# A change to a kernel

A Trainium2 kernel in Tile for eight cores. Each change is traced through the code before it is run; then its result is given, and at the end why.

## The inputs

From the reference program:

~~~python
kernel_name = 'mk_xattn_ffn_d1_seqx_r8_83caf0'
~~~

The reference program's inputs, by name, type and shape, before any split over the cores:

~~~text
x: bfloat16 [32, 64, 512]
ctx_4096: bfloat16 [32, 64, 512]
L0_xattn_Wq: bfloat16 [512, 64]
L0_xattn_Wk: bfloat16 [512, 64]
L0_xattn_Wv: bfloat16 [512, 64]
L0_xattn_Wo: bfloat16 [64, 512]
L0_xattn_bo: bfloat16 [64]
L0_xattn_g: bfloat16 [1, 64, 1]
L0_ffn_U_top: bfloat16 [512, 64]
L0_ffn_S_top: bfloat16 [64]
L0_ffn_Vh_top: bfloat16 [64, 512]
L0_ffn_U_tail: bfloat16 [512, 448]
L0_ffn_S_tail: bfloat16 [448]
L0_ffn_Vh_tail: bfloat16 [448, 512]
L0_ffn_U_tail_r: bfloat16 [512, 4]
L0_ffn_S_tail_r: bfloat16 [4]
L0_ffn_Vh_tail_r: bfloat16 [4, 512]
L0_ffn_alpha: bfloat16 [64]
L0_ffn_beta: bfloat16 [64]
L0_ffn_D: bfloat16 [4]
L0_ffn_R: bfloat16 [4, 4]
L0_ffn_bias: bfloat16 [512]
~~~

## The kernel

This version passes the check below.

~~~python
import concourse.bass as bass
import concourse.tile as tile
from concourse import mybir
from concourse.libnrt import PhysicalAddress
from concourse.replica_groups import get_dma_mask_from_physical, logical_to_physical_core_id
BF = mybir.dt.bfloat16
F32 = mybir.dt.float32
AF = mybir.ActivationFunctionType
ALU = mybir.AluOpType
AX = mybir.AxisListType
ET = mybir.EngineType
ALL = ("core_a", "core_b", "hbm")
def input_shard_spec():
    return {
        "x": (ALL, None, None),
        "ctx_4096": (ALL, None, None),
        "L0_ffn_U_top": (ALL, None),
        "L0_ffn_U_tail": (ALL, None),
        "L0_ffn_U_tail_r": (ALL, None),
    }
def kernel(tc: tile.TileContext, ins: dict, outs: list) -> None:
    nc = tc.nc
    out = outs[0]
    I = {k.replace("L0_xattn_", "").replace("L0_ffn_", ""): v for k, v in ins.items()}
    with (
        nc.allow_low_precision("bf16 intermediates"),
        nc.allow_non_contiguous_dma("small parameter vectors"),
        tc.tile_pool(name="per", bufs=1) as per,
        tc.tile_pool(name="wk", bufs=2) as wkp,
        tc.tile_pool(name="lg", bufs=2, space=bass.MemoryType.PSUM) as lgp,
        tc.tile_pool(name="acc", bufs=2, space=bass.MemoryType.PSUM) as accp,
        tc.tile_pool(name="atp", bufs=1, space=bass.MemoryType.PSUM) as atp,
        tc.tile_pool(name="smp", bufs=1, space=bass.MemoryType.PSUM) as smp,
        tc.manual_schedule(),
    ):
        def T(name, shape, dt=BF):
            return per.tile(shape, dt, name=name)
        def acc(dt=F32, n=512):
            return accp.tile([128, n], dt, name="acc" if dt == F32 else "accb", tag="acc")
        V_, S_, G_, A_, P_ = nc.vector, nc.sync, nc.gpsimd, nc.scalar, nc.tensor
        ctx = [T(f"ctx{P}", [128, 512]) for P in range(2)]
        xin = [T(f"xin{P}", [128, 512]) for P in range(2)]
        wk, wq, wv = (T(n, [128, 4, 64]) for n in ("wk", "wq", "wv"))
        wo = T("wo", [64, 512])
        V = T("V", [128, 4, 512])
        U = T("U", [64, 512])
        Vr = T("Vr", [4, 512])
        Rm = T("Rm", [4, 4])
        sS = T("sS", [128, 4])
        sab = T("sab", [64, 2])
        sr = T("sr", [4, 2])
        g_bc = T("g_bc", [128, 64])
        bo_r = T("bo_r", [1, 64])
        bias_bc = T("bias_bc", [128, 512])
        def pair(t, P):
            return t[2 * P:2 * P + 2, :, :].rearrange("b c n -> (b c) n")
        def rows(w):
            return w[:, :].rearrange("(j p) c -> p j c", p=128)
        ident = T("ident", [128, 128])
        sel2 = T("sel2", [128, 2])
        ones = T("ones", [128, 1])
        one_r = T("one_r", [1, 128])
        c512 = T("c512", [128, 128])
        mhalf = T("mhalf", [128, 8], F32)
        wobd = T("wobd", [128, 4, 2, 64])
        Gbd = T("Gbd", [128, 8, 128])
        warm = T("warm", [128, 512])
        UrT = T("UrT", [4, 64])
        sums = smp.tile([128, 512], F32, name="sums")
        V_.memset(warm[:], 0.0)
        V_.memset(ones[:], 1.0)
        V_.memset(one_r[:], 1.0)
        V_.memset(sel2[:], 0.0)
        V_.memset(sel2[0:64, 0:1], 1.0)
        V_.memset(sel2[64:128, 1:2], 1.0)
        V_.memset(mhalf[:], -0.5)
        V_.memset(c512[:], 1.0 / 512)
        V_.memset(wobd[:], 0.0)
        V_.memset(Gbd[:], 0.0)
        G_.memset(ident[:], 0.0)
        G_.affine_select(out=ident[:], in_=ident[:], compare_op=ALU.not_equal, fill=1.0, base=0, pattern=[[-1, 128]], channel_multiplier=1)
        S_.dma_start(out=wk[:], in_=rows(I["Wk"]))
        A_.dma_start(out=ctx[0][:], in_=pair(I["ctx_4096"], 0))
        S_.dma_start(out=xin[0][:], in_=pair(I["x"], 0))
        A_.dma_start(out=wq[:], in_=rows(I["Wq"]))
        S_.dma_start(out=xin[1][:], in_=pair(I["x"], 1))
        A_.dma_start(out=wo[:], in_=I["Wo"][:, :])
        S_.dma_start(out=wv[:], in_=rows(I["Wv"]))
        A_.dma_start(out=ctx[1][:], in_=pair(I["ctx_4096"], 1))
        G_.dma_start(out=sS[0:64, 0:1], in_=I["S_top"][:].unsqueeze(1))
        G_.dma_start(out=sab[:, 0:1], in_=I["alpha"][:].unsqueeze(1))
        G_.dma_start(out=sab[:, 1:2], in_=I["beta"][:].unsqueeze(1))
        G_.dma_start(out=sS[64:128, 0:1], in_=I["S_tail"][0:64].unsqueeze(1))
        G_.dma_start(out=sS[:, 1:4], in_=I["S_tail"][64:448].rearrange("(j p) -> p j", p=128))
        S_.dma_start(out=U[:, 0:64], in_=I["U_top"][:, :])
        S_.dma_start(out=U[:, 64:512], in_=I["U_tail"][:, :])
        S_.dma_start(out=V[:, 1:4, :], in_=I["Vh_tail"][64:448, :].rearrange("(j p) n -> p j n", p=128))
        S_.dma_start(out=V[0:64, 0, :], in_=I["Vh_top"][:, :])
        S_.dma_start(out=V[64:128, 0, :], in_=I["Vh_tail"][0:64, :])
        S_.dma_start(out=sr[:, 0:1], in_=I["S_tail_r"][:].unsqueeze(1))
        S_.dma_start(out=sr[:, 1:2], in_=I["D"][:].unsqueeze(1))
        S_.dma_start(out=Rm[:], in_=I["R"][:, :])
        S_.dma_start(out=UrT[:], in_=I["U_tail_r"][:, :].rearrange("o r -> r o"))
        S_.dma_start(out=Vr[:], in_=I["Vh_tail_r"][:, :])
        S_.dma_start(out=bo_r[:], in_=I["bo"][:].unsqueeze(0))
        S_.dma_start(out=g_bc[:], in_=I["g"][0, :, 0].partition_broadcast(128))
        S_.dma_start(out=bias_bc[:], in_=I["bias"][:].partition_broadcast(128))
        xn = [T(f"xn{P}", [128, 512]) for P in range(2)]
        xc = [T(f"xc{P}", [128, 512]) for P in range(2)]
        xb = [T(f"xb{P}", [128, 512]) for P in range(2)]
        mv = T("mv", [128, 2, 2], F32)
        vpe = T("vpe", [128, 2], F32)
        rstd1 = T("rstd1", [128, 2], F32)
        def ln1_stats(P):
            st = wkp.tile([128, 6], F32, name="st")
            V_.bn_stats(out=st[:], in_=xin[P][:])
            V_.bn_aggr(out=mv[:, P, :], in_=st[:])
            V_.tensor_scalar(vpe[:, P:P + 1], mv[:, P, 1:2], 1e-5, None, op0=ALU.add)
            G_.tensor_tensor(rstd1[:, P:P + 1], vpe[:, P:P + 1], mhalf[:, 0:1], op=ALU.pow)
        def ln1_apply(P):
            V_.tensor_scalar(xn[P][:], xin[P][:], mv[:, P, 0:1], rstd1[:, P:P + 1], op0=ALU.subtract, op1=ALU.mult)
        def x_side(P):
            G_.tensor_scalar(xc[P][:], xin[P][:], mv[:, P, 0:1], None, op0=ALU.subtract)
            G_.tensor_tensor(xb[P][:], xin[P][:], bias_bc[:], op=ALU.add)
        def transpose_dup(w, name):
            ps = acc(BF)
            for j in range(4):
                for d in range(2):
                    P_.transpose(ps[64 * d:64 * d + 64, j * 128:(j + 1) * 128], w[:, j, :], ident[:])
            t = T(name, [128, 512])
            V_.tensor_copy(t[:], ps[:])
            return t
        def transpose4(src, name):
            ps = acc(BF)
            for c in range(4):
                P_.transpose(ps[:, c * 128:(c + 1) * 128], src[:, c * 128:(c + 1) * 128], ident[:])
            t = T(name, [128, 512])
            V_.tensor_copy(t[:], ps[:])
            return t
        lgt = {}
        et = {}
        def logits(tile_id):
            kind, P, i = tile_id
            ps = lgp.tile([128, 2, 512], F32, name="lg", tag="lg")
            for b in range(2):
                r = slice(64 * b, 64 * b + 64)
                if kind == "k":
                    P_.matmul(ps[:, b, :], lhsT=ctx[P][r, i * 128:(i + 1) * 128], rhs=wkT[r, :], start=True, stop=True)
                else:
                    P_.matmul(ps[:, b, :], lhsT=wqT[r, i * 128:(i + 1) * 128], rhs=xn[P][r, :], start=True, stop=True)
            lgt[tile_id] = ps
        def expo(tile_id):
            kind, P, i = tile_id
            t = T(f"e{kind}{P}{i}", [128, 2, 512])
            A_.activation(t[:], lgt[tile_id][:], AF.Exp)
            et[tile_id] = t
        aps = [None, None]
        AT = [None, None]
        MT = [None, None]
        kinv = T("kinv", [128, 2, 8], F32)
        Rall = T("Rall", [128, 2, 4, 16])
        pn = [[None] * 4 for _ in range(2)]
        def k_acc(P, c):
            if c == 0:
                aps[P] = atp.tile([128, 512], F32, name="aps")
            for b in range(2):
                P_.matmul(aps[P][64 * b:64 * b + 64, :], lhsT=ctxT[P][:, c * 128 + 64 * b:c * 128 + 64 * b + 64], rhs=et["k", P, c][:, b, :], start=(c == 0), stop=(c == 3))
        def k_evict(P):
            t = T(f"AT{P}", [128, 512])
            A_.copy(t[:], aps[P][:])
            AT[P] = t
        def k_sum(P, c):
            sps = sums[:, 128 + 8 * P:136 + 8 * P]
            for j in range(4):
                for b in range(2):
                    P_.matmul(sps[:, j * 2 + b:j * 2 + b + 1], lhsT=et["k", P, c][:, b, j * 128:(j + 1) * 128], rhs=ones[:], start=False, stop=(c == 3), skip_group_check=True)
            if c == 3:
                V_.reciprocal(kinv[:, P, :], sps[:, 0:8])
        def make_MT(P):
            mps = acc()
            for h in range(8):
                pr = slice(64 * (h % 2), 64 * (h % 2) + 64)
                P_.matmul(mps[pr, (h // 2) * 128:(h // 2) * 128 + 128], lhsT=AT[P][:, h * 64:(h + 1) * 64], rhs=Gbd[:, h, :], start=True, stop=True)
            t = T(f"MT{P}", [128, 4, 2, 64])
            V_.tensor_tensor(t[:].rearrange("p j b o -> p (j b) o"), mps[:].rearrange("p (k o) -> p k o", o=64), kinv[:, P, :].unsqueeze(2).broadcast_to([128, 8, 64]), op=ALU.mult)
            MT[P] = t
        def q_sum(P, j):
            sps = sums[:, (P * 4 + j) * 16:(P * 4 + j) * 16 + 16]
            for b in range(2):
                for c in range(4):
                    k = (b * 4 + c) * 2
                    P_.matmul(sps[:, k:k + 2], lhsT=et["q", P, j][:, b, c * 128:(c + 1) * 128], rhs=sel2[:], start=False, stop=True, skip_group_check=True)
            V_.reciprocal(Rall[:, P, j, :], sps[:, 0:16])
        def q_norm(P, j):
            bps = accp.tile([128, 2, 512], BF, name="bps", tag="acc")
            for b in range(2):
                for c in range(4):
                    for hp in range(2):
                        k = (b * 4 + c) * 2 + hp
                        P_.transpose(bps[64 * hp:64 * hp + 64, b, c * 128:(c + 1) * 128], Rall[:, P, j, k:k + 1].broadcast_to([128, 64]), ident[:])
            t = T(f"p{P}{j}", [128, 2, 512])
            V_.tensor_tensor(t[:], et["q", P, j][:], bps[:], op=ALU.mult)
            pn[P][j] = t
        fps_ = [None, None]
        def final(P, js):
            if fps_[P] is None:
                fps_[P] = acc() if P == 0 else lgp.tile([128, 2, 512], F32, name="lg", tag="lg")[:, 0, :]
                P_.matmul(fps_[P][:], lhsT=one_r[:], rhs=bo_r[:].unsqueeze(1).broadcast_to([1, 8, 64]), start=True, stop=False, skip_group_check=True)
            for j in js:
                for c in range(4):
                    for b in range(2):
                        k = c * 128 + b * 64
                        P_.matmul(fps_[P][:, k:k + 64], lhsT=pn[P][j][:, b, c * 128:(c + 1) * 128], rhs=MT[P][:, j, b, :], start=False, stop=(j == 3 and c == 3 and b == 1), skip_group_check=True)
        def k3(t):
            return t.rearrange("p (k o) -> p k o", o=64)
        x2_, at_, sq2_ = [None, None], [None, None], [None, None]
        rn_, og_, rs_, xa_, z_, ab_ = {}, {}, {}, {}, {}, {}
        def t1(P, act_sqrt):
            fps = fps_[P]
            sq = wkp.tile([128, 512], BF, name="sq")
            A_.activation(sq[:], fps[:], AF.Square)
            og = wkp.tile([128, 512], BF, name="og")
            V_.tensor_tensor(k3(og[:]), k3(fps[:]), g_bc[:].unsqueeze(1).broadcast_to([128, 8, 64]), op=ALU.mult)
            ss = wkp.tile([128, 8], F32, name="ss")
            V_.tensor_reduce(ss[:], k3(sq[:]), axis=AX.X, op=ALU.add)
            V_.tensor_scalar(ss[:], ss[:], 1e-24, 1.0 / 64, op0=ALU.max, op1=ALU.mult)
            rn = wkp.tile([128, 8], F32, name="rn")
            if act_sqrt:
                sr_ = wkp.tile([128, 8], F32, name="srt")
                A_.activation(sr_[:], ss[:], AF.Sqrt)
                V_.reciprocal(rn[:], sr_[:])
            else:
                G_.tensor_tensor(rn[:], ss[:], mhalf[:], op=ALU.pow)
            rn_[P], og_[P] = rn, og
        def t2(P):
            at = wkp.tile([128, 512], BF, name="at")
            V_.tensor_tensor(k3(at[:]), k3(og_[P][:]), rn_[P][:].unsqueeze(2).broadcast_to([128, 8, 64]), op=ALU.mult)
            x2 = wkp.tile([128, 512], BF, name="x2")
            V_.tensor_tensor(x2[:], at[:], xT[P][:], op=ALU.add)
            sq2 = wkp.tile([128, 512], BF, name="sq2")
            x2_[P], at_[P], sq2_[P] = x2, at, sq2
        def t3(P):
            x2, at, sq2 = x2_[P], at_[P], sq2_[P]
            A_.activation(sq2[:], x2[:], AF.Square)
            if P == 0:
                zps, abps = atp.tile([128, 512], F32, name="aps"), acc(BF)
            else:
                zps = lgp.tile([128, 2, 512], F32, name="lg", tag="lg")[:, 0, :]
                abps = acc(BF)
            sps = sums[:, 144 + 2 * P:146 + 2 * P]
            for c in range(4):
                cs = slice(c * 128, (c + 1) * 128)
                P_.matmul(zps[:], lhsT=x2[:, cs], rhs=wall[:, :, c * 64:(c + 1) * 64], start=(c == 0), stop=(c == 3))
            for src, k in ((x2, 0), (sq2, 1)):
                for c in range(4):
                    cs = slice(c * 128, (c + 1) * 128)
                    P_.matmul(sps[:, k:k + 1], lhsT=src[:, cs], rhs=ones[:], start=False, stop=(c == 3), skip_group_check=True)
            for c in range(4):
                cs = slice(c * 128, (c + 1) * 128)
                P_.transpose(abps[:, cs], at[:, cs], ident[:])
            z_[P], ab_[P] = zps, abps
        def t4(P, act_sqrt):
            sps = sums[:, 144 + 2 * P:146 + 2 * P]
            ms = wkp.tile([128, 2], F32, name="ms")
            V_.tensor_scalar(ms[:], sps[:, 0:2], 1.0 / 512, None, op0=ALU.mult)
            nv = wkp.tile([128, 1], F32, name="nv")
            V_.scalar_tensor_tensor(nv[:], ms[:, 0:1], ms[:, 0:1], ms[:, 1:2], op0=ALU.mult, op1=ALU.subtract)
            rs = wkp.tile([128, 1], F32, name="rs")
            vv = wkp.tile([128, 1], F32, name="vv")
            nw = wkp.tile([128, 1], F32, name="nw")
            V_.tensor_scalar(nw[:], nv[:], 0.0, -1e-5, op0=ALU.min, op1=ALU.add)
            if act_sqrt:
                A_.activation(vv[:], nw[:], AF.Sqrt, scale=-1.0)
            else:
                G_.tensor_scalar(vv[:], nw[:], -1.0, None, op0=ALU.mult)
                G_.tensor_tensor(rs[:], vv[:], mhalf[:, 0:1], op=ALU.pow)
            xa = wkp.tile([128, 512], BF, name="xa")
            V_.tensor_tensor(xa[:], ab_[P][:], xb[P][:], op=ALU.add)
            if act_sqrt:
                V_.reciprocal(rs[:], vv[:])
            rs_[P], xa_[P] = rs, xa
        def t5(P):
            V_.scalar_tensor_tensor(y[P][:], z_[P][:], rs_[P][:], xa_[P][:], op0=ALU.mult, op1=ALU.add)
        def make_G1():
            wops = acc(BF)
            for j in range(4):
                P_.transpose(wops[:, j * 64:(j + 1) * 64], wo[:, j * 128:(j + 1) * 128], ident[0:64, 0:64])
            for h in range(2):
                pr = slice(64 * h, 64 * h + 64)
                V_.tensor_scalar(wobd[pr, :, h, :], wops[pr, 0:256].rearrange("p (j o) -> p j o", o=64), 0.125, None, op0=ALU.mult)
        def make_G2():
            gps = acc()
            for j in range(4):
                for d in range(2):
                    P_.matmul(gps[64 * d:64 * d + 64, j * 128:(j + 1) * 128], lhsT=wv[:, j, :], rhs=wobd[:, j, :, :].rearrange("p a o -> p (a o)"), start=True, stop=True)
            Gs = T("Gs", [128, 8, 64])
            V_.tensor_copy(Gs[:], gps[:].rearrange("p (h o) -> p h o", o=64))
            for b in range(2):
                pr = slice(64 * b, 64 * b + 64)
                G_.tensor_copy(Gbd[pr, :, 64 * b:64 * b + 64], Gs[pr, :, :])
        W = {}
        def weff_s():
            s1 = T("s1", [128, 4], F32)
            G_.tensor_copy(s1[:], sS[:])
            tmp = T("tmp", [64, 1], F32)
            G_.tensor_tensor(tmp[:], sS[0:64, 0:1], sab[:, 0:1], op=ALU.mult)
            G_.tensor_tensor(tmp[:], tmp[:], sab[:, 1:2], op=ALU.add)
            G_.tensor_scalar(s1[0:64, 0:1], tmp[:], 0.0, None, op0=ALU.max)
            W["s1"] = s1
        def weff_s2():
            BdT = T("BdT", [4, 64])
            srr = T("srr", [4, 1], F32)
            G_.tensor_scalar(srr[:], sr[:, 1:2], 0.0, None, op0=ALU.max)
            G_.tensor_tensor(srr[:], srr[:], sr[:, 0:1], op=ALU.mult)
            G_.tensor_scalar(BdT[:], UrT[:], srr[:], None, op0=ALU.mult)
            W["BdT"] = BdT
        def weff_1():
            s1 = W["s1"]
            ups = acc(BF)
            for j in range(4):
                P_.transpose(ups[:, j * 64:(j + 1) * 64], U[:, j * 128:(j + 1) * 128], ident[0:64, 0:64])
            UT = T("UT", [128, 4, 64])
            V_.tensor_tensor(UT[:], ups[:, 0:256].rearrange("p (j o) -> p j o", o=64), s1[:].unsqueeze(2).broadcast_to([128, 4, 64]), op=ALU.mult)
            W["UT"] = UT
        def weff_2a():
            BdT = W["BdT"]
            P_.matmul(sums[0:4, 256:320], lhsT=Rm[:], rhs=BdT[:], start=False, stop=True, skip_group_check=True)
            BRT = T("BRT", [4, 64])
            V_.tensor_copy(BRT[:], sums[0:4, 256:320])
            W["BRT"] = BRT
        def weff_2(its):
            UT, BRT = W["UT"], W["BRT"]
            if 0 in its:
                W["wps"] = acc()
            wps = W["wps"]
            for it in its:
                for j in (1, 2, 3, 0):
                    P_.matmul(wps[:, it * 64:(it + 1) * 64], lhsT=V[:, j, it * 128:(it + 1) * 128], rhs=UT[:, j, :], start=(j == 1), stop=False)
                P_.matmul(wps[:, it * 64:(it + 1) * 64], lhsT=Vr[:, it * 128:(it + 1) * 128], rhs=BRT[:], start=False, stop=True)
            if 3 not in its:
                return
            wsb = T("wsb", [128, 4, 64])
            V_.tensor_copy(wsb[:].rearrange("p a o -> p (a o)"), wps[:, 0:256])
            W["wsb"] = wsb
        def weff_3():
            wsb = W["wsb"]
            cmps = sums[:, 192:256]
            for it in range(4):
                P_.matmul(cmps[:, 0:64], lhsT=c512[:], rhs=wsb[:, it, :], start=False, stop=(it == 3), skip_group_check=True)
            V_.tensor_tensor(wc[:].rearrange("p (a o) -> p a o", o=64), wsb[:], cmps[:, 0:64].unsqueeze(1).broadcast_to([128, 4, 64]), op=ALU.subtract)
        wc = T("wc", [128, 256])
        wall = T("wall", [128, 8, 256])
        recv = T("recv", [128, 7, 2, 512])
        y = [T(f"y{P}", [128, 512]) for P in range(2)]
        ov = out[:, :, :].rearrange("(r q b) c n -> (b c) r q n", q=2, b=2)
        groups = [list(range(8))]
        with tc.collective(replica_groups=groups, shared_outs=[wall[:], recv[:]], sems=3) as cc:
            def gather_w():
                inc = cc.remote_dma_broadcast_einops(wall[:], wc[:], remote_sem=cc.sems[0], repeat="R p f -> S p R f")
                cc.wait_inc(cc.sems[0], inc, acquire=[wall[:]])
            def send(P):
                for arm in tc.SwitchCoreId([ET.Pool, ET.SP], n=128):
                    rank = arm.logical % 8
                    base = arm.logical - rank
                    tgt = PhysicalAddress.from_phys(logical_to_physical_core_id(base, 0))
                    if rank != 0:
                        mask = get_dma_mask_from_physical(arm.pa.phys, tgt.phys)
                        cc.remote_dma(recv[:, rank - 1, P, :], y[P][:], remote_sem=cc.sems[1 + P], pid=tgt.pnc, routing_id=tgt.rid, dma_engine_mask=mask)
                    else:
                        tot = 0
                        for r in range(1, 8):
                            src = logical_to_physical_core_id(base + r, 0)
                            tot += bin(get_dma_mask_from_physical(src, tgt.phys)).count("1")
                        nc.sync.dma_start(out=ov[:, 0, P, :], in_=y[P][:])
                        cc.wait_inc(cc.sems[1 + P], tot, acquire=[recv[:, :, P, :]])
                        nc.sync.dma_start(out=ov[:, 1:8, P, :], in_=recv[:, :, P, :])
            def setT(lst, P, src, name):
                return lambda: lst.__setitem__(P, transpose4(src[P], name))
            def keep_warm(n, w=512):
                t = lgp.tile([128, 2, 512], F32, name="lg", tag="lg")
                for _ in range(n):
                    P_.matmul(t[:, 0, 0:w], lhsT=warm[:, 0:128], rhs=warm[:, 0:w], start=True, stop=True)
            keep_warm(4)
            P_.matmul(sums[:, 511:512], lhsT=warm[:, 0:128], rhs=ones[:], start=True, stop=True, skip_group_check=True)
            ctxT = [None, None]
            xT = [None, None]
            order = [("k", 0, 0), ("k", 0, 1), ("q", 0, 0), ("k", 0, 2), ("q", 0, 1), ("k", 0, 3), ("q", 0, 2), ("k", 1, 0),
                     ("q", 0, 3), ("k", 1, 1), ("q", 1, 0), ("k", 1, 2), ("q", 1, 1), ("k", 1, 3), ("q", 1, 2), ("q", 1, 3)]
            wkT = transpose_dup(wk, "wkT")
            ln1_stats(0)
            ctxT[0] = transpose4(ctx[0], "ctxT0")
            logits(order[0])
            wqT = transpose_dup(wq, "wqT")
            logits(order[1])
            ln1_apply(0)
            weff_s()
            ex = {
                0: [lambda: ln1_stats(1)],
                1: [setT(ctxT, 1, ctx, "ctxT1"), make_G1, lambda: ln1_apply(1)],
                2: [make_G2, weff_s2],
                4: [weff_1, weff_2a],
                6: [lambda: weff_2([0, 1])],
                7: [lambda: weff_2([2, 3]), lambda: k_evict(0)],
                8: [lambda: make_MT(0), weff_3, gather_w, lambda: x_side(0)],
                10: [setT(xT, 0, xc, "xT0"), lambda: final(0, [0, 1]), lambda: x_side(1)],
                11: [lambda: final(0, [2, 3])],
                12: [lambda: t1(0, False), setT(xT, 1, xc, "xT1")],
                14: [lambda: k_evict(1), lambda: t2(0), lambda: make_MT(1)],
            }
            for i, t in enumerate(order):
                expo(t)
                if i + 2 < len(order):
                    logits(order[i + 2])
                if t[0] == "k":
                    k_acc(*t[1:])
                else:
                    q_sum(*t[1:])
                if i and order[i - 1][0] == "q":
                    q_norm(*order[i - 1][1:])
                if t[0] == "k":
                    k_sum(*t[1:])
                for f in ex.get(i, []):
                    f()
            dummy = T("dummy", [128, 1], F32)
            A_.activation(dummy[:], ones[:], AF.Sqrt)
            final(1, [0, 1, 2])
            q_norm(1, 3)
            final(1, [3])
            t3(0)
            t1(1, True)
            t4(0, False)
            t5(0)
            send(0)
            keep_warm(4)
            t2(1)
            t3(1)
            t4(1, True)
            t5(1)
            send(1)
~~~

## The check

Each version is built for the chip and then run in the instruction-level simulator with its race detector on. The run must end, and the outputs must be finite and agree with the reference within bounds. A version can fail by a data race, a semaphore race, a deadlock, NaN or inf, wrong values, a read of memory that it has not written, or a refusal by the build. The simulator fills memory that was never written with NaN and refuses most reads of bytes that still belong to an earlier tile. Tile gives a tile its slot at its first write; tiles of one tag take their slots in the order in which the code first writes them, while other ready work may be reordered; a deadlock over slots is found when the kernel is built.

## Change 1, to the kernel above

~~~diff
--- before.py
+++ after.py
@@ -119,8 +119,9 @@
             G_.tensor_tensor(rstd1[:, P:P + 1], vpe[:, P:P + 1], mhalf[:, 0:1], op=ALU.pow)
         def ln1_apply(P):
             V_.tensor_scalar(xn[P][:], xin[P][:], mv[:, P, 0:1], rstd1[:, P:P + 1], op0=ALU.subtract, op1=ALU.mult)
-        def x_side(P):
+        def x_c(P):
             G_.tensor_scalar(xc[P][:], xin[P][:], mv[:, P, 0:1], None, op0=ALU.subtract)
+        def x_b(P):
             G_.tensor_tensor(xb[P][:], xin[P][:], bias_bc[:], op=ALU.add)
         def transpose_dup(w, name):
             ps = acc(BF)
@@ -141,13 +142,19 @@
         et = {}
         def logits(tile_id):
             kind, P, i = tile_id
-            ps = lgp.tile([128, 2, 512], F32, name="lg", tag="lg")
-            for b in range(2):
-                r = slice(64 * b, 64 * b + 64)
-                if kind == "k":
+            if kind == "k":
+                ps = lgp.tile([128, 2, 512], F32, name="lg", tag="lg")
+                for b in range(2):
+                    r = slice(64 * b, 64 * b + 64)
                     P_.matmul(ps[:, b, :], lhsT=ctx[P][r, i * 128:(i + 1) * 128], rhs=wkT[r, :], start=True, stop=True)
-                else:
-                    P_.matmul(ps[:, b, :], lhsT=wqT[r, i * 128:(i + 1) * 128], rhs=xn[P][r, :], start=True, stop=True)
+            else:
+                hf, jp = divmod(i, 2)
+                ps = lgp.tile([128, 2, 512], F32, name="lg", tag="lg")
+                for jj in range(2):
+                    for b in range(2):
+                        r = slice(64 * b, 64 * b + 64)
+                        j = jp * 2 + jj
+                        P_.matmul(ps[:, b, jj * 256:(jj + 1) * 256], lhsT=wqT[r, j * 128:(j + 1) * 128], rhs=xn[P][r, hf * 256:(hf + 1) * 256], start=True, stop=True)
             lgt[tile_id] = ps
         def expo(tile_id):
             kind, P, i = tile_id
@@ -184,81 +191,91 @@
             t = T(f"MT{P}", [128, 4, 2, 64])
             V_.tensor_tensor(t[:].rearrange("p j b o -> p (j b) o"), mps[:].rearrange("p (k o) -> p k o", o=64), kinv[:, P, :].unsqueeze(2).broadcast_to([128, 8, 64]), op=ALU.mult)
             MT[P] = t
-        def q_sum(P, j):
-            sps = sums[:, (P * 4 + j) * 16:(P * 4 + j) * 16 + 16]
-            for b in range(2):
-                for c in range(4):
-                    k = (b * 4 + c) * 2
-                    P_.matmul(sps[:, k:k + 2], lhsT=et["q", P, j][:, b, c * 128:(c + 1) * 128], rhs=sel2[:], start=False, stop=True, skip_group_check=True)
-            V_.reciprocal(Rall[:, P, j, :], sps[:, 0:16])
-        def q_norm(P, j):
+        def q_sum(P, i):
+            sps = sums[:, (P * 4 + i) * 16:(P * 4 + i) * 16 + 16]
+            e = et["q", P, i]
+            for m in range(8):
+                P_.matmul(sps[:, 2 * m:2 * m + 2], lhsT=e[:, m // 4, (m % 4) * 128:(m % 4 + 1) * 128], rhs=sel2[:], start=False, stop=True, skip_group_check=True)
+            V_.reciprocal(Rall[:, P, i, :], sps[:, 0:16])
+        def q_norm(P, i):
             bps = accp.tile([128, 2, 512], BF, name="bps", tag="acc")
-            for b in range(2):
-                for c in range(4):
-                    for hp in range(2):
-                        k = (b * 4 + c) * 2 + hp
-                        P_.transpose(bps[64 * hp:64 * hp + 64, b, c * 128:(c + 1) * 128], Rall[:, P, j, k:k + 1].broadcast_to([128, 64]), ident[:])
-            t = T(f"p{P}{j}", [128, 2, 512])
-            V_.tensor_tensor(t[:], et["q", P, j][:], bps[:], op=ALU.mult)
-            pn[P][j] = t
-        fps_ = [None, None]
-        def final(P, js):
-            if fps_[P] is None:
-                fps_[P] = acc() if P == 0 else lgp.tile([128, 2, 512], F32, name="lg", tag="lg")[:, 0, :]
-                P_.matmul(fps_[P][:], lhsT=one_r[:], rhs=bo_r[:].unsqueeze(1).broadcast_to([1, 8, 64]), start=True, stop=False, skip_group_check=True)
-            for j in js:
-                for c in range(4):
-                    for b in range(2):
-                        k = c * 128 + b * 64
-                        P_.matmul(fps_[P][:, k:k + 64], lhsT=pn[P][j][:, b, c * 128:(c + 1) * 128], rhs=MT[P][:, j, b, :], start=False, stop=(j == 3 and c == 3 and b == 1), skip_group_check=True)
+            for m in range(8):
+                for hp in range(2):
+                    k = 2 * m + hp
+                    P_.transpose(bps[64 * hp:64 * hp + 64, m // 4, (m % 4) * 128:(m % 4 + 1) * 128], Rall[:, P, i, k:k + 1].broadcast_to([128, 64]), ident[:])
+            t = T(f"p{P}{i}", [128, 2, 512])
+            V_.tensor_tensor(t[:], et["q", P, i][:], bps[:], op=ALU.mult)
+            pn[P][i] = t
+        fps_ = {}
+        def final(P, hf, jps):
+            if (P, hf) not in fps_:
+                fps_[P, hf] = acc(n=256)
+                P_.matmul(fps_[P, hf][:], lhsT=one_r[:], rhs=bo_r[:].unsqueeze(1).broadcast_to([1, 4, 64]), start=True, stop=False, skip_group_check=True)
+            f = fps_[P, hf]
+            for jp in jps:
+                t = pn[P][hf * 2 + jp]
+                for jj in range(2):
+                    for c in range(2):
+                        for b in range(2):
+                            k = c * 128 + b * 64
+                            P_.matmul(f[:, k:k + 64], lhsT=t[:, b, (jj * 2 + c) * 128:(jj * 2 + c + 1) * 128], rhs=MT[P][:, jp * 2 + jj, b, :], start=False, stop=(jp == 1 and jj == 1 and c == 1 and b == 1), skip_group_check=True)
         def k3(t):
             return t.rearrange("p (k o) -> p k o", o=64)
-        x2_, at_, sq2_ = [None, None], [None, None], [None, None]
         rn_, og_, rs_, xa_, z_, ab_ = {}, {}, {}, {}, {}, {}
-        def t1(P, act_sqrt):
-            fps = fps_[P]
-            sq = wkp.tile([128, 512], BF, name="sq")
-            A_.activation(sq[:], fps[:], AF.Square)
-            og = wkp.tile([128, 512], BF, name="og")
-            V_.tensor_tensor(k3(og[:]), k3(fps[:]), g_bc[:].unsqueeze(1).broadcast_to([128, 8, 64]), op=ALU.mult)
-            ss = wkp.tile([128, 8], F32, name="ss")
-            V_.tensor_reduce(ss[:], k3(sq[:]), axis=AX.X, op=ALU.add)
+        ss_ = {}
+        x2_ = [T(f"x2{P}", [128, 512]) for P in range(2)]
+        at_ = [T(f"at{P}", [128, 512]) for P in range(2)]
+        sq2_ = [T(f"sq2{P}", [128, 512]) for P in range(2)]
+        def half(hf):
+            return slice(hf * 256, (hf + 1) * 256)
+        def t1a(P, hf):
+            sq = wkp.tile([128, 256], BF, name="sq")
+            A_.activation(sq[:], fps_[P, hf][:], AF.Square)
+            ss_[P, hf] = sq
+        def t1b(P, hf):
+            og = wkp.tile([128, 256], BF, name="og")
+            V_.tensor_tensor(k3(og[:]), k3(fps_[P, hf][:]), g_bc[:].unsqueeze(1).broadcast_to([128, 4, 64]), op=ALU.mult)
+            og_[P, hf] = og
+        def t1c(P, hf, act_sqrt):
+            ss = wkp.tile([128, 4], F32, name="ss")
+            V_.tensor_reduce(ss[:], k3(ss_[P, hf][:]), axis=AX.X, op=ALU.add)
             V_.tensor_scalar(ss[:], ss[:], 1e-24, 1.0 / 64, op0=ALU.max, op1=ALU.mult)
-            rn = wkp.tile([128, 8], F32, name="rn")
+            rn = wkp.tile([128, 4], F32, name="rn")
             if act_sqrt:
-                sr_ = wkp.tile([128, 8], F32, name="srt")
+                sr_ = wkp.tile([128, 4], F32, name="srt")
                 A_.activation(sr_[:], ss[:], AF.Sqrt)
+                rn_[P, hf] = (rn, sr_)
+            else:
+                G_.tensor_tensor(rn[:], ss[:], mhalf[:, 0:4], op=ALU.pow)
+                rn_[P, hf] = (rn, None)
+        def t2(P, hf):
+            rn, sr_ = rn_[P, hf]
+            if sr_ is not None:
                 V_.reciprocal(rn[:], sr_[:])
-            else:
-                G_.tensor_tensor(rn[:], ss[:], mhalf[:], op=ALU.pow)
-            rn_[P], og_[P] = rn, og
-        def t2(P):
-            at = wkp.tile([128, 512], BF, name="at")
-            V_.tensor_tensor(k3(at[:]), k3(og_[P][:]), rn_[P][:].unsqueeze(2).broadcast_to([128, 8, 64]), op=ALU.mult)
-            x2 = wkp.tile([128, 512], BF, name="x2")
-            V_.tensor_tensor(x2[:], at[:], xT[P][:], op=ALU.add)
-            sq2 = wkp.tile([128, 512], BF, name="sq2")
-            x2_[P], at_[P], sq2_[P] = x2, at, sq2
-        def t3(P):
+            h = half(hf)
+            V_.tensor_tensor(k3(at_[P][:, h]), k3(og_[P, hf][:]), rn[:].unsqueeze(2).broadcast_to([128, 4, 64]), op=ALU.mult)
+            V_.tensor_tensor(x2_[P][:, h], at_[P][:, h], xT[P][:, h], op=ALU.add)
+        def t3(P, hf):
             x2, at, sq2 = x2_[P], at_[P], sq2_[P]
-            A_.activation(sq2[:], x2[:], AF.Square)
-            if P == 0:
-                zps, abps = atp.tile([128, 512], F32, name="aps"), acc(BF)
-            else:
-                zps = lgp.tile([128, 2, 512], F32, name="lg", tag="lg")[:, 0, :]
-                abps = acc(BF)
+            h = half(hf)
+            A_.activation(sq2[:, h], x2[:, h], AF.Square)
+            if hf == 0:
+                if P == 0:
+                    z_[P], ab_[P] = atp.tile([128, 512], F32, name="aps"), acc(BF)
+                else:
+                    lgz = lgp.tile([128, 2, 512], F32, name="lg", tag="lg")
+                    z_[P], ab_[P] = lgz[:, 0, :], acc(BF)
+            zps, abps = z_[P], ab_[P]
             sps = sums[:, 144 + 2 * P:146 + 2 * P]
-            for c in range(4):
-                cs = slice(c * 128, (c + 1) * 128)
-                P_.matmul(zps[:], lhsT=x2[:, cs], rhs=wall[:, :, c * 64:(c + 1) * 64], start=(c == 0), stop=(c == 3))
+            cs_ = [slice(c * 128, (c + 1) * 128) for c in range(4)]
+            my = (0, 1) if hf == 0 else (2, 3)
+            for c in my:
+                P_.matmul(zps[:], lhsT=x2[:, cs_[c]], rhs=wall[:, :, c * 64:(c + 1) * 64], start=(c == 0), stop=(c == 3), skip_group_check=True)
             for src, k in ((x2, 0), (sq2, 1)):
-                for c in range(4):
-                    cs = slice(c * 128, (c + 1) * 128)
-                    P_.matmul(sps[:, k:k + 1], lhsT=src[:, cs], rhs=ones[:], start=False, stop=(c == 3), skip_group_check=True)
-            for c in range(4):
-                cs = slice(c * 128, (c + 1) * 128)
-                P_.transpose(abps[:, cs], at[:, cs], ident[:])
-            z_[P], ab_[P] = zps, abps
+                for c in my:
+                    P_.matmul(sps[:, k:k + 1], lhsT=src[:, cs_[c]], rhs=ones[:], start=False, stop=(c == 3), skip_group_check=True)
+            for c in my:
+                P_.transpose(abps[:, cs_[c]], at[:, cs_[c]], ident[:])
         def t4(P, act_sqrt):
             sps = sums[:, 144 + 2 * P:146 + 2 * P]
             ms = wkp.tile([128, 2], F32, name="ms")
@@ -354,7 +371,7 @@
         y = [T(f"y{P}", [128, 512]) for P in range(2)]
         ov = out[:, :, :].rearrange("(r q b) c n -> (b c) r q n", q=2, b=2)
         groups = [list(range(8))]
-        with tc.collective(replica_groups=groups, shared_outs=[wall[:], recv[:]], sems=3) as cc:
+        with tc.collective(replica_groups=groups, shared_outs=[wall[:], recv[:]], sems=9) as cc:
             def gather_w():
                 inc = cc.remote_dma_broadcast_einops(wall[:], wc[:], remote_sem=cc.sems[0], repeat="R p f -> S p R f")
                 cc.wait_inc(cc.sems[0], inc, acquire=[wall[:]])
@@ -363,17 +380,22 @@
                     rank = arm.logical % 8
                     base = arm.logical - rank
                     tgt = PhysicalAddress.from_phys(logical_to_physical_core_id(base, 0))
+                    def sem(r):
+                        return cc.sems[1] if P == 0 else cc.sems[1 + r]
+                    def mask(r):
+                        return get_dma_mask_from_physical(logical_to_physical_core_id(base + r, 0), tgt.phys)
                     if rank != 0:
-                        mask = get_dma_mask_from_physical(arm.pa.phys, tgt.phys)
-                        cc.remote_dma(recv[:, rank - 1, P, :], y[P][:], remote_sem=cc.sems[1 + P], pid=tgt.pnc, routing_id=tgt.rid, dma_engine_mask=mask)
+                        cc.remote_dma(recv[:, rank - 1, P, :], y[P][:], remote_sem=sem(rank), pid=tgt.pnc, routing_id=tgt.rid, dma_engine_mask=mask(rank))
                     else:
-                        tot = 0
-                        for r in range(1, 8):
-                            src = logical_to_physical_core_id(base + r, 0)
-                            tot += bin(get_dma_mask_from_physical(src, tgt.phys)).count("1")
                         nc.sync.dma_start(out=ov[:, 0, P, :], in_=y[P][:])
-                        cc.wait_inc(cc.sems[1 + P], tot, acquire=[recv[:, :, P, :]])
-                        nc.sync.dma_start(out=ov[:, 1:8, P, :], in_=recv[:, :, P, :])
+                        cnt = {r: bin(mask(r)).count("1") for r in range(1, 8)}
+                        if P == 0:
+                            cc.wait_inc(sem(1), sum(cnt.values()), acquire=[recv[:, :, P, :]])
+                            nc.sync.dma_start(out=ov[:, 1:8, P, :], in_=recv[:, :, P, :])
+                        else:
+                            for r in (1, 2, 4, 3, 5, 6, 7):
+                                cc.wait_inc(sem(r), cnt[r], acquire=[recv[:, r - 1, P, :]])
+                                nc.sync.dma_start(out=ov[:, r, P, :], in_=recv[:, r - 1, P, :])
             def setT(lst, P, src, name):
                 return lambda: lst.__setitem__(P, transpose4(src[P], name))
             def keep_warm(n, w=512):
@@ -385,7 +407,7 @@
             ctxT = [None, None]
             xT = [None, None]
             order = [("k", 0, 0), ("k", 0, 1), ("q", 0, 0), ("k", 0, 2), ("q", 0, 1), ("k", 0, 3), ("q", 0, 2), ("k", 1, 0),
-                     ("q", 0, 3), ("k", 1, 1), ("q", 1, 0), ("k", 1, 2), ("q", 1, 1), ("k", 1, 3), ("q", 1, 2), ("q", 1, 3)]
+                     ("q", 0, 3), ("k", 1, 1), ("k", 1, 2), ("q", 1, 0), ("k", 1, 3), ("q", 1, 1), ("q", 1, 2), ("q", 1, 3)]
             wkT = transpose_dup(wk, "wkT")
             ln1_stats(0)
             ctxT[0] = transpose4(ctx[0], "ctxT0")
@@ -397,43 +419,55 @@
             ex = {
                 0: [lambda: ln1_stats(1)],
                 1: [setT(ctxT, 1, ctx, "ctxT1"), make_G1, lambda: ln1_apply(1)],
-                2: [make_G2, weff_s2],
+                2: [weff_s2],
+                3: [make_G2, lambda: x_c(0)],
                 4: [weff_1, weff_2a],
-                6: [lambda: weff_2([0, 1])],
-                7: [lambda: weff_2([2, 3]), lambda: k_evict(0)],
-                8: [lambda: make_MT(0), weff_3, gather_w, lambda: x_side(0)],
-                10: [setT(xT, 0, xc, "xT0"), lambda: final(0, [0, 1]), lambda: x_side(1)],
-                11: [lambda: final(0, [2, 3])],
-                12: [lambda: t1(0, False), setT(xT, 1, xc, "xT1")],
-                14: [lambda: k_evict(1), lambda: t2(0), lambda: make_MT(1)],
+                5: [lambda: x_c(1)],
+                6: [lambda: k_evict(0), lambda: weff_2([0, 1]), lambda: x_b(0)],
+                7: [lambda: make_MT(0), lambda: weff_2([2, 3])],
+                8: [lambda: final(0, 0, [0, 1]), weff_3, gather_w, setT(xT, 0, xc, "xT0"), lambda: t1b(0, 0)],
+                9: [lambda: t1a(0, 0), lambda: t1c(0, 0, False)],
+                10: [setT(xT, 1, xc, "xT1"), lambda: x_b(1)],
+                11: [lambda: final(0, 1, [0, 1]), lambda: t2(0, 0), lambda: t1b(0, 1)],
+                12: [lambda: t1a(0, 1), lambda: t1c(0, 1, False)],
+                13: [lambda: t3(0, 0)],
+                14: [lambda: k_evict(1), lambda: make_MT(1), lambda: t2(0, 1)],
+                15: [lambda: t3(0, 1), lambda: final(1, 0, [0, 1]), lambda: t1b(1, 0), lambda: t1a(1, 0)],
             }
+            pend = []
             for i, t in enumerate(order):
                 expo(t)
                 if i + 2 < len(order):
                     logits(order[i + 2])
                 if t[0] == "k":
                     k_acc(*t[1:])
+                    pend.append(t[1:])
                 else:
                     q_sum(*t[1:])
+                    for z in pend:
+                        k_sum(*z)
+                    pend = []
                 if i and order[i - 1][0] == "q":
                     q_norm(*order[i - 1][1:])
-                if t[0] == "k":
-                    k_sum(*t[1:])
                 for f in ex.get(i, []):
                     f()
             dummy = T("dummy", [128, 1], F32)
             A_.activation(dummy[:], ones[:], AF.Sqrt)
-            final(1, [0, 1, 2])
+            final(1, 1, [0])
             q_norm(1, 3)
-            final(1, [3])
-            t3(0)
-            t1(1, True)
+            t1c(1, 0, True)
             t4(0, False)
+            final(1, 1, [1])
+            t1a(1, 1)
+            t1b(1, 1)
+            t2(1, 0)
+            t1c(1, 1, True)
+            t3(1, 0)
             t5(0)
             send(0)
-            keep_warm(4)
-            t2(1)
-            t3(1)
+            keep_warm(3)
+            t2(1, 1)
+            t3(1, 1)
             t4(1, True)
             t5(1)
             send(1)
~~~

### Trace

1. Hunks in order.
   - `x_side` splits into `x_c` and `x_b`.
   - `logits` for "q" writes four 256-column matmuls into one `lg` tile, with token half `hf` and pair `jp`.
   - `q_sum`, `q_norm` and `final` re-index. `fps_` becomes four `acc(n=256)` tiles; it was one `acc` and one `lg`.
   - `t1` becomes `t1a/b/c`. `t2` and `t3` run per half, with `x2_`, `at_` and `sq2_` now in `per`.
   - `sems=9`, with seven per-sender semaphores for P=1.
   - `order` changes at positions 10 to 13, `k_sum` is deferred through `pend`, and `ex` and the tail are re-placed.

2. Q logits indices. For i=3, `divmod(3, 2)` gives hf=1, jp=1. With jj=0, j=2 and `ps[:, b, 0:256]` is written; with jj=1, j=3 and 256:512 is written. The rhs is `xn[P][r, 256:512]`, so shapes are 64x128 against 64x256. Does the second `start=True` in a bank spoil the first half? The Trainium skill's PSUM page says it clears bits and not data, and the first half is complete. Do two row tiles share a bank? b=0 always writes bank 0 of the tile and b=1 bank 1, so no bank is written from both row tiles.

3. Sums and normalisation. `e[:, m // 4, (m % 4) * 128:...]` with m=6 is b=1, jj=1, c=0, sums columns 12:14 of its 16. `q_norm` writes the reciprocal to the same b and column block, in partition halves hp. `pn` therefore matches `et`. `sums` use is 0:128 for q, 128:144 for k, 144:148 for `t3`, 192:256 and 256:320 for the weight, and 511: disjoint. The only `start=True` there is column 511, before the loop, so every first write finds a clear bit and overwrites.

4. `final(0,1,[0,1])`: `pn[0][2]` and `pn[0][3]` are used; jp=1, jj=1 takes `MT[P][:, 3, b, :]`. Output columns are c*128+b*64, up to 192:256. The bias matmul has rhs [1,4,64], which fills 256 columns, and its start is the only one in that bank. All four j are summed. In `t2`, `half(1)` is columns 256:512, matching token chunks 2 and 3 of `xT`. `t3` hf=1 uses c=2,3; z gets start at c=0 and stop at c=3, alone in its bank. The values agree.

5. Deferred `k_sum`. `pend` holds (0,0),(0,1) until i=2; (0,2) until 4; (0,3) until 6; `make_MT(0)` at 7 reads `kinv` after it. For P=1: (1,0) at 8, then (1,1),(1,2) at 11, (1,3) at 13, and `make_MT(1)` at 14. `et` tiles are in `per` with distinct names, so they stay live. None is left pending at the end.

6. Sources before use. `x_c(0)` is at 3 and xT0 at 8; `x_c(1)` at 5 and xT1 at 10. `make_G2` at 3 precedes `make_MT(0)` at 7. `weff_s2` at 2 precedes `weff_2a` at 4, `wsb` is at 7, and `weff_3` and `gather_w` are at 8. `t3(0,0)` at 13 reads `wall` after the acquire. `pn[0][0]` and `pn[0][1]` come at i=3 and 5, before `final` at 8; `pn[0][3]` comes at 9, before 11. `t2(0,0)` at 11 follows `t1c` at 9, and `t2(0,1)` at 14 follows `t1c` at 12. `og` and `sq` have at most two live tiles: og(0,1) is written after `t2(0,0)`, and og(1,0) after `t2(0,1)`.

7. Tag `aps`, bufs=1. aps[0] is evicted at 6, before `k_acc(1,0)` at 7. z_[0] is first written at 13, but `k_evict(1)` is coded at 14. Does that close a cycle? `k_evict(1)` needs `k_acc(1,3)` from i=12, and on ScalarE it sits behind the sq2 Square and expo(14). expo(14) reads logits issued at i=12, and the Square needs `t2(0,0)`. Nothing there waits on z. TensorE simply waits for ScalarE. The earlier code had the same shape: its `k_acc(1,0)` at i=7 came before `k_evict(0)` in ex[7]. No cycle here.

8. Tag `acc`, bufs=2, middle of the loop. i=6: wps. i=7: bps(0,2), then mps, in the other slot, then the wsb copy frees wps. i=8: fps(0,0) and the xT0 transposes. i=9: bps(0,3) beside fps(0,0), freed by `t1a`. i=11: fps(0,1); i=12: bps(1,0). At most two are live.

9. Tag `acc`, tail. ab_[0] takes a slot at 13 and keeps it until the `xa` add in `t4(0, False)`. The other slot serves bps(1,1), mps(1), bps(1,2), fps(1,0), then fps(1,1) from `final(1, 1, [0])`. Next is `q_norm(1, 3)`, which needs a slot. fps(1,1) cannot free, since `final(1, 1, [1])` needs `pn[1][3]`. Only ab_[0] can free, through the `xa` add, coded after the `pn[1][3]` multiply on the same VectorE. If VectorE kept code order strictly, this would be a deadlock.

10. Does the add depend on that multiply? `xa` reads `ab_[0]`, finished by `t3(0,1)` at 15, and `xb[0]`, written at 6. The statistics ops before it in `t4` read `sums` 144:146, also finished at 15. None reads `pn[1][3]`, bps or fps(1,1). The given rule fixes only the first-write order within a tag and allows other ready work to be reordered. The add is ready, so it can go first and free the slot for bps(1,3). ab_[1] then takes a slot after bps(1,3), in code order. What `tc.manual_schedule()` does to this freedom is not printed, so this place stays the main doubt.

11. Tag `lg`: logits(15) is written at 13; afterwards come lgz and one `keep_warm(3)` tile. lgz is held to `t5(1)` and nothing else asks for a third. The banks are 4+2+1+1 = 8, unchanged.

12. Semaphores. P=0 uses sems[1] with the summed count as before. For P=1, r=1..7 uses sems[2..8], within nine; each has one sender and the wait equals that sender's mask count. The order 1,2,4,3,5,6,7 covers every rank once, and each output DMA reads only the acquired `recv[:, r - 1, P, :]`. The mask is built from the same core ids on both sides, so the counts agree. With one sender per semaphore no foreign increment can meet a wait.

13. Operand rules. Pool reads only SBUF: `ss`, `mhalf[:, 0:4]`, `xin`, `mv`, `bias_bc`. `t1b` takes one PSUM input, `fps`, plus `g_bc`. PSUM fp32 offsets are element-aligned. `t1c` computes the Sqrt on ScalarE, and the reciprocal follows in `t2` after it, reading the `sr_` kept in `rn_`. DVE reads of `sums` against TensorE writes to the same bank are serialised by Tile's bank tracking.

14. Weighing. Indices, accumulation flags and semaphores agree. The riskiest new access is the first write of bps in `q_norm(1, 3)`, with both `acc` slots taken; it is closed only if the independent `xa` add, `V_.tensor_tensor(xa[:], ab_[P][:], xb[P][:], op=ALU.add)`, is let ahead, as the stated reordering allows. A pass is forecast, with a slot deadlock as the chief alternative.

Verdict before the run: it passes the check (chance of passing: 60 in 100).

### Result

The version deadlocked.

~~~text
concourse.bass_interp.DeadlockException: Deadlock detected!
Tile bps_874 (needed by I-875, InstMatmult from kernel.py::205) is waiting for a slot of tag 'acc' of pool 'acc' (bufs=2); all of that tag's slots are held by acc_864, accb_747.
If the tiles on a line above must be live at the same time, raise bufs= for their tag or give some of them another tag.
Core 0, ins I-876, InstMatmult from kernel.py::205 deadlocked waiting for instruction I-875, InstMatmult from kernel.py::205 to start in instruction I-876
Core 0, ins I-877, InstMatmult from kernel.py::205 deadlocked waiting for instruction I-875, InstMatmult from kernel.py::205 to start in instruction I-877
Core 0, ins I-879, InstMatmult from kernel.py::205 deadlocked waiting for instruction I-876, InstMatmult from kernels/tile_own_e
~~~

## Trying a fix

Step 9 found this: the message's bps_874 is the tile of `q_norm(1, 3)`, acc_864 is fps(1,1) and accb_747 is ab_[0]; I-875 waits on both. Step 10's reordering did not happen. The `xa` add must be coded before that `q_norm`. The last message line is cut.

~~~diff
--- before.py
+++ after.py
@@ -455,7 +455,7 @@
             A_.activation(dummy[:], ones[:], AF.Sqrt)
             final(1, 1, [0])
+            t4(0, False)
             q_norm(1, 3)
             t1c(1, 0, True)
-            t4(0, False)
             final(1, 1, [1])
             t1a(1, 1)
~~~

With `t4(0, False)` first, its `xa` add needs only `ab_[0]`, the sums from `t3(0, 1)` and `xb[0]`, all produced earlier. It frees a slot for bps, whose multiply frees it again for ab_[1], while fps(1,1) keeps the other. No tile or count is added. The remaining risk is a second fault further down the tail or in the seven per-sender semaphores, which the deadlock hid; their counts look right. Chance of passing: 88 in 100.

The patched version passed the check.

The run confirms that coding `t4(0, False)` before `q_norm(1, 3)` cures the deadlock; the patched version was not run on a chip. The try's "I-875 waits on both" is inexact: one slot from either holder is enough, and the patch frees only `ab_[0]`'s. The `pn[1][3]` multiply now stands behind the VectorE work of `t4(0, False)`. No printed place needs the same mend.

## Why change 1 failed

The rule, from the message together with the code's order: a third tile of a two-slot tag deadlocks when the last readers of both holders wait for it, by data or by their place on an engine. Being coded before a last reader is not enough: `z_[0]` is written at 13 into the one slot of `aps`, ahead of `k_evict(1)` at 14, which waits for nothing behind that write. The original kernel held `fps_[1]` in `lg` and called `t3(0)` only after `q_norm(1, 3)`.

On a chip. The build stops while the instructions are being ordered, so no program exists and nothing reaches a chip.

The trace in hindsight. Step 9 reached the cycle: both holders, the third tile, and the condition that VectorE keeps code order. Step 10 then went wrong: "The add is ready, so it can go first and free the slot for bps(1,3)." It took permission to reorder ready work as a promise that the add would be moved ahead. Step 14 rested its forecast of a pass on the same promise.

The printed code gave no ground for that promise, and step 10 itself noted that the effect of `tc.manual_schedule()` is not printed. Step 7 had relied on code order on ScalarE, with `k_evict(1)` "behind the sq2 Square and expo(14)", so two steps used opposite assumptions. The original tail was a further sign, since the change undid both of its protections.

The recounts in steps 3, 5, 8 and 11 stand.

To carry over. When a change adds a tile to a tag, starts one earlier or holds one longer in a kernel under `tc.manual_schedule()`, count the holders at each first write that it touches. Where all slots are held, require that the last readers of at least one holder wait for nothing behind that write, neither by data nor by their place on an engine. Do not rely on a ready reader being moved forward.
